# A change to a kernel

A Trainium2 kernel in raw Bass. Each change is traced through the code before it is run; then its result is given, and at the end why.

## The inputs

From the reference program:

~~~python
kernel_name = 'mk_seq_preln_d1_jaxref_r8_d6c5cf'
~~~

The reference program's inputs, by name, type and shape:

~~~text
L0_attn_x: float32 [16, 256, 128]
L0_attn_w_qkv: float32 [384, 128]
L0_attn_b_qkv: float32 [384]
L0_attn_w_proj: float32 [128, 128]
L0_attn_b_proj: float32 [128]
L0_ffn_Wqkv: float32 [6, 128, 3072]
L0_ffn_q_scale: float32 [6, 64]
L0_ffn_k_scale: float32 [6, 64]
L0_ffn_Wo: float32 [6, 1024, 128]
L0_ffn_ln_g: float32 [6, 128]
L0_ffn_ln_b: float32 [6, 128]
L0_ffn_W1: float32 [6, 128, 682]
L0_ffn_b1: float32 [6, 682]
L0_ffn_W2: float32 [6, 341, 128]
L0_ffn_b2: float32 [6, 128]
~~~

## The kernel

This version passes the check below. Parts that the changes do not touch are left out, as marked.

~~~python
from contextlib import ExitStack
import numpy as np
import concourse.bass as bass
from concourse import mybir
ALU = mybir.AluOpType
ACT = mybir.ActivationFunctionType
F32 = mybir.dt.float32
BF16 = mybir.dt.bfloat16
I32 = mybir.dt.int32
AX_X = mybir.AxisListType.X
P = 128
SEQS, N_TOK, DIM = 16, 256, 128
TOKENS = SEQS * N_TOK
DEPTH = 6
HEADS, DIM_HEAD = 16, 64
INNER = HEADS * DIM_HEAD
DIM_INNER = int(DIM * 4 * 2 / 3)
HEAD_DIM0 = DIM // HEADS
SCALE0 = HEAD_DIM0 ** -0.5
QK_SCALE = 8.0
WINDOW = 32
BLOCK_Q = 64
BLOCK_K = BLOCK_Q + WINDOW
BLOCKS = N_TOK // BLOCK_Q
PADDED = N_TOK + WINDOW
QUADS = 8
UNIT = 512
UNITS = TOKENS // UNIT
LN_EPS = 1e-5
RSQRT_MAGIC = 1597463007.0
NEWTON_OPS = 11
FIRST_N = 2
F_CHUNKS = [(c * P, min(P, DIM_INNER - c * P)) for c in range(-(-DIM_INNER // P))]
NF = len(F_CHUNKS)
DEEP_STEPS = [
    ([("PJ", 0)], [("PJ", 1)], []),
    ([("PJ", 2)], [("PJ", 3)], []),
    ([("PJ", 4)], [], [("V", 0)]),
    ([("PJ", 5)], [("V", 1)], [("V", 2)]),
    ([("PJ", 6)], [("TK", 0)], [("V", 3)]),
    ([("PJ", 7)], [("TQ", 0), ("TK", 1)], [("V", 4)]),
    ([("TQ", 1)], [("TK", 2), ("TQ", 2)], [("V", 5)]),
    ([("TK", 3)], [("V", 6), ("TQ", 3)], [("V", 7)]),
]
FIRST_STEPS = [
    ([("Q", 0)], [], []), ([("K", 0)], [], []), ([], [], [("V0", 0)]), ([], [], [("V0", 1)]),
    ([], [], [("V0", 2)]), ([], [], [("V0", 3)]), ([], [], []), ([], [], []),
]
STEPS = QUADS
EXP_LAG, PT_LAG, PV_LAG = 1, 2, 3
PROJECT_STEP = 3
INPUT_STEP = 4
DRAIN = PROJECT_STEP + 1
class Geometry:
    def __init__(self, first):
        self.first = first
        self.steps = FIRST_STEPS if first else DEEP_STEPS
        order = [item for step in self.steps for place in step for item in place]
        assert len(order) % 3 == 0
        self.order = order
        self.index = {item: j for j, item in enumerate(order)}
        self.act_index = {item: j for j, item in enumerate(i for i in order if i[0] != "V0")}
        self.dve_index = {item: j for j, item in enumerate(i for i in order if i[0] not in ("V", "Q", "K"))}
        self.acts, self.dves = len(self.act_index), len(self.dve_index)
        self.items = len(order)
        self.quads_per_out = 4 if first else 2
        self.outs = QUADS // self.quads_per_out
        self.chunks = 1 if first else INNER // P
        self.lead = WINDOW // 2 if first else WINDOW
class Buffers:
    pass
def counts(e, n, pers):
    if isinstance(n, int):
        c = {per: n * per for per in pers}
    else:
        c = {per: (e.snap(n * per) if per > 1 else n) for per in pers}
    return c, {per: v - per for per, v in c.items()}, {per: v + per for per, v in c.items()}
def bf16_parts_matmul(e, out, stat, moving, start, stop, skip=False):
    (sh, sl), (mh, ml) = stat, moving
    e.matmul(out, sh, mh, start=start, stop=False, skip_group_check=skip)
    e.matmul(out, sh, ml, start=False, stop=False, skip_group_check=skip)
    return e.matmul(out, sl, mh, start=False, stop=stop, skip_group_check=skip)
def rsqrt_op(e, i, x, y, a, src, floor, scale):
    if i == 0:
        return e.tensor_scalar(x, src, floor, scale, ALU.max, ALU.mult)
    if i == 1:
        return e.tensor_scalar(y.bitcast(I32), x.bitcast(I32), -0.5, RSQRT_MAGIC, ALU.mult, ALU.add)
    if i % 3 == 2:
        return e.tensor_tensor(a, y, y, ALU.mult)
    if i % 3 == 0:
        return e.scalar_tensor_tensor(a, a, -0.5, x, ALU.mult, ALU.mult)
    return e.scalar_tensor_tensor(y, a, 1.5, y, ALU.add, ALU.mult)
def quad_heads(g, m):
    t, quad = divmod(m, 4)
    if g.first:
        return t, 32 * quad, 32, [(r, 4 * quad + r) for r in range(4)]
    half, odd = divmod(quad, 2)
    return t, 64 * odd, 64, [(4 * half + j, 8 * half + 2 * j + odd) for j in range(4)]
class AttentionSems:
    def __init__(self, ctx, nc, tag):
        def sem(name):
            return ctx.enter_context(nc.semaphore(f"{tag}_{name}"))
        self.x_hi = sem("x_hi")
        self.x_lo = sem("x_lo")
        self.work_full = sem("work_full")
        self.work_read = sem("work_read")
        self.work_free = sem("work_free")
        self.rotated = sem("rotated")
        self.newton = sem("newton")
        self.k_scaled = sem("k_scaled")
        self.scores = sem("scores")
        self.row_max = sem("row_max")
        self.neg_max = sem("neg_max")
        self.exps = sem("exps")
        self.recip = sem("recip")
        self.probs = sem("probs")
        self.pt_full = sem("pt_full")
        self.pt_copied = sem("pt_copied")
        self.pv_full = sem("pv_full")
        self.out_hi = sem("out_hi")
        self.out_lo = sem("out_lo")
        self.proj_full = sem("proj_full")
        self.residual = sem("residual")
def pe_credit(e, g, s):
    e.sem_inc(s.work_full, FIRST_N * g.items)
    e.sem_inc(s.scores, FIRST_N * 8)
    e.sem_inc(s.pt_full, FIRST_N * 8)
    e.sem_inc(s.pv_full, FIRST_N * 8)
    e.sem_inc(s.proj_full, FIRST_N)
def act_credit(e, g, s):
    e.sem_inc(s.x_hi, FIRST_N * 2)
    e.sem_inc(s.work_read, FIRST_N * g.acts)
    e.sem_inc(s.exps, FIRST_N * 8)
    e.sem_inc(s.pt_copied, FIRST_N * 8)
    e.sem_inc(s.out_hi, FIRST_N * g.outs)
def dve_credit(e, g, s):
    e.sem_inc(s.x_lo, FIRST_N * 2)
    e.sem_inc(s.work_free, FIRST_N * g.dves)
    e.sem_inc(s.newton, FIRST_N * 2 * NEWTON_OPS)
    e.sem_inc(s.row_max, FIRST_N * 8)
    e.sem_inc(s.neg_max, FIRST_N * 8)
    e.sem_inc(s.recip, FIRST_N * 8)
    e.sem_inc(s.out_lo, FIRST_N * g.outs)
    e.sem_inc(s.residual, FIRST_N)
def pool_credit(e, g, s):
    e.sem_inc(s.rotated, FIRST_N * 8)
    e.sem_inc(s.k_scaled, FIRST_N * 4)
    e.sem_inc(s.probs, FIRST_N * 8)
def pe_item(e, g, s, b, item, c, nxt):
    kind, u = item
    j = g.index[item]
    bank = b.work[j % 3]
    before = g.order[j - 3]
    if before in g.dve_index:
        e.wait_ge(s.work_free, c[g.dves] + g.dve_index[before] + 1 - (g.dves if j < 3 else 0))
    else:
        e.wait_ge(s.work_read, c[g.acts] + g.act_index[before] + 1 - (g.acts if j < 3 else 0))
    if kind == "PJ":
        isq, t, half = u // 4, (u % 4) // 2, u % 2
        col = (0 if isq else INNER) + 512 * half
        tok = slice(g.lead + P * t, g.lead + P * (t + 1))
        for k, (xp, wp) in enumerate([(b.xh, b.wh), (b.xh, b.wl), (b.xl, b.wh)]):
            mm = e.matmul(bank[:, :], xp[:, nxt, tok], wp[:, col:col + 512], start=(k == 0), stop=(k == 2))
    elif kind == "V":
        blk, half = divmod(u, 2)
        col = 2 * INNER + 512 * half
        tok = slice(BLOCK_Q * blk, BLOCK_Q * blk + BLOCK_K)
        for k, (xp, wp) in enumerate([(b.xh, b.wh), (b.xh, b.wl), (b.xl, b.wh)]):
            mm = e.matmul(bank[0:BLOCK_K, :], xp[:, nxt, tok], wp[:, col:col + 512], start=(k == 0), stop=(k == 2))
    elif kind in ("TQ", "TK"):
        if kind == "TQ":
            e.wait_ge(s.rotated, c[8] + 4 + u + 1)
            src = b.rot[:, 4 + u, :]
        else:
            e.wait_ge(s.k_scaled, c[4] + u + 1)
            src = b.rot[:, u, :]
        for p in range(4):
            mm = e.transpose(bank[:, P * p:P * (p + 1)], src[:, P * p:P * (p + 1)], b.ident[:, :])
    elif kind in ("Q", "K"):
        col = 0 if kind == "Q" else DIM
        tok = slice(g.lead, g.lead + N_TOK)
        mm = e.matmul(bank[:, 0:N_TOK], b.w0[:, col:col + P], b.x0[:, nxt, tok], start=True, stop=True)
    else:
        tok = slice(BLOCK_Q * u, BLOCK_Q * u + BLOCK_K)
        mm = e.matmul(bank[0:BLOCK_K, 0:DIM], b.x0[:, nxt, tok], b.w0[:, 2 * DIM:3 * DIM], start=True, stop=True)
    mm.then_inc(s.work_full, 1)
def pe_scores(e, g, s, b, m, c, par):
    t, row, rows, heads = quad_heads(g, m)
    bank = b.scores[m % 2]
    e.wait_ge(s.exps, c[8] + m - 1)
    if m == 0 and g.first:
        e.wait_ge(s.work_read, c[g.acts] + g.acts)
    elif m == 0:
        e.wait_ge(s.work_free, c[g.dves] + max(g.dve_index[(k, u)] for k in ("TQ", "TK") for u in (0, 1)) + 1)
    elif m == 4 and not g.first:
        e.wait_ge(s.work_free, c[g.dves] + g.dves)
    mask = b.maskb[:, b.mask_of(g, t), :].unsqueeze(1).broadcast_to([P, 4, BLOCK_K])
    e.matmul(bank[:, 0:4 * BLOCK_K].rearrange("p (h k) -> p h k", h=4), b.identb[:, :], mask,
             start=True, stop=False, skip_group_check=True)
    r = slice(row, row + rows)
    for k in range(2):
        blk = 2 * t + k
        for j, (slot, _) in enumerate(heads):
            qs = slice(P * t + BLOCK_Q * k, P * t + BLOCK_Q * (k + 1))
            ks = slice(BLOCK_Q * blk, BLOCK_Q * blk + BLOCK_K)
            out = bank[64 * k:64 * k + 64, BLOCK_K * j:BLOCK_K * (j + 1)]
            stop = k == 1 and j == 3
            if g.first:
                last = e.matmul(out, b.q0[r, par, slot, qs], b.k0[r, par, ks], start=False, stop=stop, skip_group_check=True)
            else:
                last = bf16_parts_matmul(e, out, (b.qh[r, par, slot, qs], b.ql[r, par, slot, qs]),
                                         (b.kh[r, par, slot, ks], b.kl[r, par, slot, ks]), False, stop, skip=True)
    last.then_inc(s.scores, 1)
def pe_transpose_probs(e, g, s, b, m, c):
    e.wait_ge(s.probs, c[8] + m + 1)
    e.wait_ge(s.pt_copied, c[8] + m - 1)
    if m == 2:
        e.wait_ge(s.residual, c[1] + 0)
    for j in range(4):
        mm = e.transpose(b.pt[m % 2][0:BLOCK_K, P * j:P * (j + 1)], b.probs[:, m % 4, j, :], b.ident[:, :])
    mm.then_inc(s.pt_full, 1)
def pe_values(e, g, s, b, m, c, par):
    t, row, rows, heads = quad_heads(g, m)
    e.wait_ge(s.pt_copied, c[8] + m + 1)
    if m == 0:
        if g.first:
            e.wait_ge(s.work_free, c[g.dves] + g.dves)
        else:
            e.wait_ge(s.work_read, c[g.acts] + g.acts)
    if m % g.quads_per_out == 0:
        done = s.out_hi if g.first else s.out_lo
        e.wait_ge(done, c[g.outs] + m // g.quads_per_out)
    for k in range(2):
        blk = 2 * t + k
        for j, (slot, h) in enumerate(heads):
            probs = b.ptf[:, m % 2, P * j + BLOCK_Q * k:P * j + BLOCK_Q * (k + 1)]
            if g.first:
                col = 128 * j + row
                mm = e.matmul(b.out[row:row + 32, BLOCK_Q * k:BLOCK_Q * (k + 1)], b.v[:, par, blk, col:col + 32],
                              probs, start=(j == 0), stop=(j == 3))
            else:
                col = P * (slot % 4) + BLOCK_Q * k
                mm = e.matmul(b.out[row:row + 64, col:col + BLOCK_Q],
                              b.v[:, par, blk, DIM_HEAD * h:DIM_HEAD * (h + 1)], probs, start=True, stop=True)
    mm.then_inc(s.pv_full, 1)
def pe_project(e, g, s, b, c):
    out = b.pt[0][:, 0:N_TOK]
    if g.first:
        e.wait_ge(s.out_hi, c[g.outs] + g.outs)
        mm = e.matmul(out, b.wo0[:, :], b.ot[:, :], start=True, stop=True)
    else:
        e.wait_ge(s.out_lo, c[g.outs] + g.outs)
        for p in range(g.chunks):
            mm = bf16_parts_matmul(e, out, (b.woh[:, p, :], b.wol[:, p, :]), (b.oth[:, p, :], b.otl[:, p, :]),
                                   p == 0, p == g.chunks - 1)
    mm.then_inc(s.proj_full, 1)
def lagging(m, lag, c, cp, par, prev, cur):
    if m >= lag:
        return (m - lag, c, par) if cur else None
    return (m - lag + QUADS, cp, 1 - par) if prev else None
def pe_slot(e, g, s, b, n, par, prev, cur, nxt):
    c, cp, cn = counts(e, n, (g.items, g.acts, g.dves, 8, 4, 2, g.outs, 1))
    for m in range(STEPS if cur else DRAIN):
        places = g.steps[m] if nxt else ([], [], [])
        if nxt and m == 0:
            e.wait_ge(s.x_hi if g.first else s.x_lo, cn[2] + 2)
        for item in places[0]:
            pe_item(e, g, s, b, item, cn, 1 - par)
        if cur:
            pe_scores(e, g, s, b, m, c, par)
        quad = lagging(m, PT_LAG, c, cp, par, prev, cur)
        if quad:
            pe_transpose_probs(e, g, s, b, quad[0], quad[1])
        for item in places[1]:
            pe_item(e, g, s, b, item, cn, 1 - par)
        quad = lagging(m, PV_LAG, c, cp, par, prev, cur)
        if quad:
            pe_values(e, g, s, b, *quad)
        if prev and m == PROJECT_STEP:
            pe_project(e, g, s, b, cp)
        for item in places[2]:
            pe_item(e, g, s, b, item, cn, 1 - par)
def pe_first_items(e, g, s, b, n):
    c, _, _ = counts(e, n, (g.items, g.acts, g.dves, 8, 4, 2))
    e.wait_ge(s.x_hi if g.first else s.x_lo, c[2] + 2)
    for step in g.steps:
        for item in step[0] + step[1] + step[2]:
            pe_item(e, g, s, b, item, c, 0)
def act_input(e, g, s, b, n, seq, par):
    c, _, _ = counts(e, n, (g.items, g.acts, g.dves, 2))
    e.wait_ge(s.work_full, c[g.items] - g.items)
    if g.first:
        e.activation(b.x0[:, par, g.lead:g.lead + N_TOK], b.X[:, bass.ds(seq * N_TOK, N_TOK)], ACT.Copy).then_inc(s.x_hi, 2)
    else:
        e.activation(b.xh[0:64, par, g.lead:PADDED], b.X[0:64, bass.ds(seq * N_TOK, N_TOK)], ACT.Copy).then_inc(s.x_hi, 1)
        e.activation(b.xh[64:P, par, g.lead + 1:PADDED], b.X[64:P, bass.ds(seq * N_TOK, N_TOK - 1)], ACT.Copy).then_inc(s.x_hi, 1)
def dve_input(e, g, s, b, n, seq, par):
    if g.first:
        return
    c, _, _ = counts(e, n, (2,))
    a = g.lead
    for k, (r, d) in enumerate([(slice(0, 64), 0), (slice(64, P), 1)]):
        e.wait_ge(s.x_hi, c[2] + k + 1)
        e.tensor_tensor(b.xl[r, par, a + d:a + N_TOK], b.X[r, bass.ds(seq * N_TOK, N_TOK - d)],
                        b.xh[r, par, a + d:a + N_TOK], ALU.subtract).then_inc(s.x_lo, 1)
def act_item(e, g, s, b, item, c, nxt):
    kind, u = item
    j = g.index[item]
    bank = b.work[j % 3]
    if kind == "V0":
        return
    e.wait_ge(s.work_full, c[g.items] + j + 1)
    if kind == "PJ":
        if u >= 2:
            e.wait_ge(s.work_free, c[g.dves] + g.dve_index[("PJ", u - 2)] + 1)
        e.activation(b.sq[:, u % 2, :], bank[:, :], ACT.Square).then_inc(s.work_read, 1)
    elif kind == "V":
        blk, half = divmod(u, 2)
        e.activation(b.v[:, nxt, blk, 512 * half:512 * (half + 1)], bank[0:BLOCK_K, :], ACT.Copy).then_inc(s.work_read, 1)
    elif kind in ("TQ", "TK"):
        t, half = divmod(u, 2)
        dst, off = (b.qh, 0) if kind == "TQ" else (b.kh, g.lead)
        e.activation(dst[:, nxt, 4 * half:4 * half + 4, off + P * t:off + P * (t + 1)],
                     bank[:, :].rearrange("p (h t) -> p h t", h=4), ACT.Copy).then_inc(s.work_read, 1)
    elif kind == "Q":
        for r in range(4):
            op = e.activation(b.q0[:, nxt, r, :], bank[:, 0:N_TOK], ACT.Identity, bias=b.qbias[:, r:r + 1],
                              scale=b.rowmask[:, r:r + 1])
        op.then_inc(s.work_read, 1)
    else:
        e.activation(b.k0[:, nxt, g.lead:g.lead + N_TOK], bank[:, 0:N_TOK], ACT.Identity, bias=b.qkb[:, 1:2]).then_inc(s.work_read, 1)
def first_values(v, par, blk):
    flat = v[:, par, blk, 0:4 * (DIM + HEAD_DIM0)].rearrange("p (r x) -> p r x", r=4)
    return flat[:, :, 0:128].rearrange("p r (g y) -> p r g y", g=4)[:, :, :, 0:HEAD_DIM0]
def act_exp(e, g, s, b, m, c, par):
    t, row, rows, heads = quad_heads(g, m)
    if m == 0 and not g.first:
        e.wait_ge(s.newton, c[2 * NEWTON_OPS] + 2 * NEWTON_OPS)
    e.wait_ge(s.neg_max, c[8] + m + 1)
    e.wait_ge(s.pt_full, c[8] + m - 3)
    for j, (_, h) in enumerate(heads):
        scale = SCALE0 if g.first else b.rq[:, par, t * HEADS + h:t * HEADS + h + 1]
        op = e.activation(b.probs[:, m % 4, j, :], b.scores[m % 2][:, BLOCK_K * j:BLOCK_K * (j + 1)], ACT.Exp,
                          bias=b.nmax[:, m % 2, j:j + 1], scale=scale, accum_out=b.den[:, m % 4, j:j + 1])
    op.then_inc(s.exps, 1)
def act_copy_pt(e, g, s, b, m, c):
    e.wait_ge(s.pt_full, c[8] + m + 1)
    e.wait_ge(s.pv_full, c[8] + m - 1)
    e.activation(b.ptf[:, m % 2, :], b.pt[m % 2][0:BLOCK_K, :], ACT.Copy).then_inc(s.pt_copied, 1)
def out_views(g, b, i, part):
    t, half = divmod(i, 2)
    return (part[:, 4 * half:4 * half + 4, P * t:P * (t + 1)],
            b.out[:, :].rearrange("p (h t) -> p h t", h=4))
def act_out_hi(e, g, s, b, i, c):
    e.wait_ge(s.pv_full, c[8] + g.quads_per_out * (i + 1))
    if i == 0:
        e.wait_ge(s.proj_full, c[1] + 0)
    if g.first:
        e.activation(b.ot[:, P * i:P * (i + 1)], b.out[:, 0:P], ACT.Copy).then_inc(s.out_hi, 1)
    else:
        dst, src = out_views(g, b, i, b.oth)
        e.activation(dst, src, ACT.Copy).then_inc(s.out_hi, 1)
def out_number(g, quad):
    return quad // g.quads_per_out if (quad + 1) % g.quads_per_out == 0 else None
def act_slot(e, g, s, b, n, seq, par, prev, cur, nxt, with_input):
    c, cp, cn = counts(e, n, (g.items, g.acts, g.dves, 8, 4, 2, g.outs, 1, 2 * NEWTON_OPS))
    for m in range(STEPS if cur else DRAIN):
        places = g.steps[m] if nxt else ([], [], [])
        for item in places[0]:
            act_item(e, g, s, b, item, cn, 1 - par)
        quad = lagging(m, EXP_LAG, c, cp, par, prev, cur)
        if quad:
            act_exp(e, g, s, b, *quad)
        for item in places[1]:
            act_item(e, g, s, b, item, cn, 1 - par)
        quad = lagging(m, PT_LAG, c, cp, par, prev, cur)
        if quad:
            act_copy_pt(e, g, s, b, quad[0], quad[1])
        quad = lagging(m, PV_LAG, c, cp, par, prev, cur)
        if quad and out_number(g, quad[0]) is not None:
            act_out_hi(e, g, s, b, out_number(g, quad[0]), quad[1])
        for item in places[2]:
            act_item(e, g, s, b, item, cn, 1 - par)
        if with_input and m == INPUT_STEP:
            act_input(e, g, s, b, n + 2, seq + 2, par)
def act_first_items(e, g, s, b, n, seq):
    act_input(e, g, s, b, n, seq, 0)
    act_input(e, g, s, b, n + 1, seq + 1, 1)
    c, _, _ = counts(e, n, (g.items, g.acts, g.dves, 4, 1))
    for step in g.steps:
        for item in step[0] + step[1] + step[2]:
            act_item(e, g, s, b, item, c, 0)
def dve_item(e, g, s, b, item, c, nxt):
    kind, u = item
    j = g.index[item]
    bank = b.work[j % 3]
    if item not in g.dve_index:
        return
    if kind == "V0":
        e.wait_ge(s.work_full, c[g.items] + j + 1)
    else:
        e.wait_ge(s.work_read, c[g.acts] + g.act_index[item] + 1)
    if kind == "PJ":
        isq, t, half = u // 4, (u % 4) // 2, u % 2
        col = (0 if isq else 2 * HEADS) + HEADS * t + 8 * half
        e.tensor_reduce(b.ss[:, nxt, col:col + 8], b.sq[:, u % 2, :].rearrange("p (h d) -> p h d", h=8), AX_X, ALU.add)
        pj = bank[:, :].rearrange("p (h s d) -> p h s d", h=8, s=2)
        first = 0 if isq else 2
        cos = b.table[:, t, first, :].rearrange("p (s d) -> p s d", s=2).unsqueeze(1).broadcast_to([P, 8, 2, 32])
        sin = b.table[:, t, first + 1, :].rearrange("p (s d) -> p s d", s=2).unsqueeze(1).broadcast_to([P, 8, 2, 32])
        e.wait_ge(s.rotated, c[8] + u - 1)
        e.tensor_tensor(b.m1[:, u % 2, :].rearrange("p (h s d) -> p h s d", h=8, s=2), pj, cos, ALU.mult)
        e.tensor_tensor(b.m2[:, u % 2, :].rearrange("p (h s d) -> p h s d", h=8, s=2), pj[:, :, ::-1, :], sin,
                        ALU.mult).then_inc(s.work_free, 1)
    elif kind in ("TQ", "TK"):
        t, half = divmod(u, 2)
        hi, lo, off = (b.qh, b.ql, 0) if kind == "TQ" else (b.kh, b.kl, g.lead)
        where = (slice(None), nxt, slice(4 * half, 4 * half + 4), slice(off + P * t, off + P * (t + 1)))
        e.tensor_tensor(lo[where], bank[:, :].rearrange("p (h t) -> p h t", h=4), hi[where],
                        ALU.subtract).then_inc(s.work_free, 1)
    else:
        e.tensor_tensor(first_values(b.v, nxt, u), bank[0:BLOCK_K, 0:DIM].rearrange("p (g r d) -> p r g d", g=4, r=4),
                        b.vbias[:, :].rearrange("p (g r d) -> p r g d", g=4, r=4), ALU.add).then_inc(s.work_free, 1)
def dve_newton(e, g, s, b, i, c, nxt):
    isq, op = divmod(i, NEWTON_OPS)
    cols = slice(0, 2 * HEADS) if isq else slice(2 * HEADS, 4 * HEADS)
    if op == 0:
        last = g.dve_index[("PJ", 7 if isq else 3)]
        e.wait_ge(s.work_free, c[g.dves] + last + 1)
    e.wait_ge(s.newton, c[2 * NEWTON_OPS] + i)
    x, a = b.nx[:, cols], b.na[:, cols]
    y = b.rq[:, nxt, :] if isq else b.rk[:, :]
    scale = 1.0 / (QK_SCALE * QK_SCALE) if isq else 1.0
    rsqrt_op(e, op, x, y, a, b.ss[:, nxt, cols], 1e-24, scale).then_inc(s.newton, 1)
def dve_max(e, g, s, b, m, c, par):
    t, row, rows, heads = quad_heads(g, m)
    e.wait_ge(s.scores, c[8] + m + 1)
    e.tensor_reduce(b.rmax[:, m % 2, :], b.scores[m % 2][:, 0:4 * BLOCK_K].rearrange("p (h k) -> p h k", h=4),
                    AX_X, ALU.max).then_inc(s.row_max, 1)
    e.wait_ge(s.row_max, c[8] + m + 1)
    if g.first:
        e.tensor_scalar(b.nmax[:, m % 2, :], b.rmax[:, m % 2, :], -SCALE0, None, ALU.mult).then_inc(s.neg_max, 1)
    else:
        h0 = t * HEADS + heads[0][1]
        e.scalar_tensor_tensor(b.nmax[:, m % 2, :], b.rmax[:, m % 2, :], -1.0, b.rq[:, par, h0:h0 + 7:2],
                               ALU.mult, ALU.mult).then_inc(s.neg_max, 1)
def dve_recip(e, g, s, b, m, c):
    e.wait_ge(s.exps, c[8] + m + 1)
    e.reciprocal(b.rden[:, m % 4, :], b.den[:, m % 4, :]).then_inc(s.recip, 1)
def dve_out_lo(e, g, s, b, i, c):
    e.wait_ge(s.out_hi, c[g.outs] + i + 1)
    dst, src = out_views(g, b, i, b.otl)
    hi, _ = out_views(g, b, i, b.oth)
    e.tensor_tensor(dst, src, hi, ALU.subtract).then_inc(s.out_lo, 1)
def dve_residual(e, g, s, b, c, seq):
    e.wait_ge(s.proj_full, c[1] + 1)
    if g.first:
        x = b.X1[:, bass.ds(seq * N_TOK, N_TOK)]
        e.scalar_tensor_tensor(x, b.pt[0][:, 0:N_TOK], b.qkb[:, 2:3], x, ALU.add, ALU.add).then_inc(s.residual, 1)
    else:
        x = b.X[:, bass.ds(seq * N_TOK, N_TOK)]
        e.tensor_tensor(x, b.pt[0][:, 0:N_TOK], x, ALU.add).then_inc(s.residual, 1)
NEWTON_AT = {2: range(0, 5), 3: range(5, 11), 6: range(11, 17), 7: range(17, 22)}
def dve_slot(e, g, s, b, n, seq, par, prev, cur, nxt, with_input):
    c, cp, cn = counts(e, n, (g.items, g.acts, g.dves, 8, 4, 2, g.outs, 1, 2 * NEWTON_OPS))
    for m in range(STEPS if cur else DRAIN):
        places = g.steps[m] if nxt else ([], [], [])
        newton = list(NEWTON_AT.get(m, ())) if nxt and not g.first else []
        def step_newton():
            if newton:
                dve_newton(e, g, s, b, newton.pop(0), cn, 1 - par)
        if cur:
            dve_max(e, g, s, b, m, c, par)
        step_newton()
        for item in places[0]:
            dve_item(e, g, s, b, item, cn, 1 - par)
        step_newton()
        quad = lagging(m, EXP_LAG, c, cp, par, prev, cur)
        if quad:
            dve_recip(e, g, s, b, quad[0], quad[1])
        step_newton()
        for item in places[1]:
            dve_item(e, g, s, b, item, cn, 1 - par)
        step_newton()
        quad = lagging(m, PV_LAG, c, cp, par, prev, cur)
        if quad and not g.first and out_number(g, quad[0]) is not None:
            dve_out_lo(e, g, s, b, out_number(g, quad[0]), quad[1])
        step_newton()
        for item in places[2]:
            dve_item(e, g, s, b, item, cn, 1 - par)
        if prev and m == PROJECT_STEP:
            dve_residual(e, g, s, b, cp, seq - 1)
        if with_input and m == INPUT_STEP:
            dve_input(e, g, s, b, n + 2, seq + 2, par)
        while newton:
            step_newton()
def dve_first_items(e, g, s, b, n, seq):
    dve_input(e, g, s, b, n, seq, 0)
    dve_input(e, g, s, b, n + 1, seq + 1, 1)
    c, _, _ = counts(e, n, (g.items, g.acts, g.dves, 8, 4, 2 * NEWTON_OPS))
    for m, step in enumerate(g.steps):
        for item in step[0] + step[1] + step[2]:
            dve_item(e, g, s, b, item, c, 0)
        if not g.first:
            for i in NEWTON_AT.get(m, ()):
                dve_newton(e, g, s, b, i, c, 0)
def pool_rotate(e, g, s, b, u, c):
    e.wait_ge(s.work_free, c[g.dves] + g.dve_index[("PJ", u)] + 1)
    e.wait_ge(s.work_full, c[g.items] + g.index[("TQ", u - 4) if u >= 4 else ("TK", u)] + 1 - g.items)
    e.tensor_tensor(b.rot[:, u, :], b.m1[:, u % 2, :], b.m2[:, u % 2, :], ALU.add).then_inc(s.rotated, 1)
def pool_scale_k(e, g, s, b, u, c):
    if u == 0:
        e.wait_ge(s.newton, c[2 * NEWTON_OPS] + NEWTON_OPS)
        e.wait_ge(s.rotated, c[8] + 4)
    t, half = divmod(u, 2)
    rk = b.rk[:, t * HEADS + 8 * half:t * HEADS + 8 * half + 8].unsqueeze(2).broadcast_to([P, 8, DIM_HEAD])
    v = b.rot[:, u, :].rearrange("p (h d) -> p h d", h=8)
    e.tensor_tensor(v, v, rk, ALU.mult).then_inc(s.k_scaled, 1)
def pool_normalise(e, g, s, b, m, c):
    e.wait_ge(s.recip, c[8] + m + 1)
    p = b.probs[:, m % 4, :, :]
    e.tensor_tensor(p, p, b.rden[:, m % 4, :].unsqueeze(2).broadcast_to([P, 4, BLOCK_K]), ALU.mult).then_inc(s.probs, 1)
SCALE_K_AT = {3: (0, 1), 4: (2,), 5: (3,)}
def pool_items(e, g, s, b, m, c):
    if g.first:
        return
    for u in SCALE_K_AT.get(m, ()):
        pool_scale_k(e, g, s, b, u, c)
    for kind, u in g.steps[m][0] + g.steps[m][1] + g.steps[m][2]:
        if kind == "PJ":
            pool_rotate(e, g, s, b, u, c)
def pool_slot(e, g, s, b, n, prev, cur, nxt):
    c, cp, cn = counts(e, n, (g.items, g.acts, g.dves, 8, 4, 2 * NEWTON_OPS))
    for m in range(STEPS if cur else DRAIN):
        quad = lagging(m, EXP_LAG, c, cp, 0, prev, cur)
        if quad:
            pool_normalise(e, g, s, b, quad[0], quad[1])
        if nxt:
            pool_items(e, g, s, b, m, cn)
def pool_first_items(e, g, s, b, n):
    c, _, _ = counts(e, n, (g.items, g.acts, g.dves, 8, 4, 2 * NEWTON_OPS))
    for m in range(STEPS):
        pool_items(e, g, s, b, m, c)
def sequences(e, first_n, slot):
    slot(first_n, 0, 0, False, True, True, True)
    with e.Fori(0, (SEQS - 4) // 2) as i:
        for k in range(2):
            seq = e.snap(i * 2 + k + 1)
            slot(e.snap(first_n + seq), seq, 1 - k, True, True, True, True)
    for seq in range(SEQS - 3, SEQS + 1):
        slot(first_n + seq, seq, seq % 2, True, seq < SEQS, seq < SEQS - 1, seq < SEQS - 2)
def pe_attention(e, g, s, b, n):
    pe_first_items(e, g, s, b, n)
    sequences(e, n, lambda n, seq, par, prev, cur, nxt, inp: pe_slot(e, g, s, b, n, par, prev, cur, nxt))
def act_attention(e, g, s, b, n):
    act_first_items(e, g, s, b, n, 0)
    sequences(e, n, lambda n, seq, par, prev, cur, nxt, inp: act_slot(e, g, s, b, n, seq, par, prev, cur, nxt, inp))
def dve_attention(e, g, s, b, n):
    dve_first_items(e, g, s, b, n, 0)
    sequences(e, n, lambda n, seq, par, prev, cur, nxt, inp: dve_slot(e, g, s, b, n, seq, par, prev, cur, nxt, inp))
def pool_attention(e, g, s, b, n):
    pool_first_items(e, g, s, b, n)
    sequences(e, n, lambda n, seq, par, prev, cur, nxt, inp: pool_slot(e, g, s, b, n, prev, cur, nxt))
class FfnSems:
    def __init__(self, ctx, nc, tag):
        def sem(name):
            return ctx.enter_context(nc.semaphore(f"{tag}_{name}"))
        self.shifted = sem("shifted")
        self.mean = sem("mean")
        self.centred = sem("centred")
        self.squares = sem("squares")
        self.variance = sem("variance")
        self.newton = sem("newton")
        self.diag = sem("diag")
        self.rstd = sem("rstd")
        self.normed = sem("normed")
        self.affine = sem("affine")
        self.up_full = sem("up_full")
        self.gelu = sem("gelu")
        self.gated = sem("gated")
        self.down_full = sem("down_full")
        self.residual = sem("residual")
def pe_ffn_credit(e, s):
    e.sem_inc(s.mean, UNITS)
    e.sem_inc(s.variance, UNITS)
    e.sem_inc(s.rstd, UNITS)
    e.sem_inc(s.up_full, NF * UNITS)
    e.sem_inc(s.down_full, UNITS)
def act_ffn_credit(e, s):
    e.sem_inc(s.shifted, UNITS)
    e.sem_inc(s.affine, UNITS)
    e.sem_inc(s.gelu, NF * UNITS)
def dve_ffn_credit(e, s):
    e.sem_inc(s.centred, UNITS)
    e.sem_inc(s.newton, NEWTON_OPS + 1)
    e.sem_inc(s.diag, UNITS)
    e.sem_inc(s.normed, UNITS)
    e.sem_inc(s.gated, NF * UNITS)
    e.sem_inc(s.residual, UNITS)
def pool_ffn_credit(e, s):
    e.sem_inc(s.squares, UNITS)
def unit(a, u):
    return a[:, bass.ds(u * UNIT, UNIT)]
def norm_source(b, plain, u):
    return unit(b.X1, u) if plain else b.xs[:, u % 2, :]
def stats_act(e, s, b, layer):
    base = layer * UNITS + UNITS
    for u in range(UNITS):
        e.wait_ge(s.centred, base + u - 1)
        e.activation(b.xs[0:64, u % 2, :], b.X[0:64, u * UNIT:(u + 1) * UNIT], ACT.Copy)
        dst = b.xs[64:P, u % 2, :].rearrange("p (q t) -> p q t", t=N_TOK)
        src = b.X[64:P, u * UNIT:(u + 1) * UNIT].rearrange("p (q t) -> p q t", t=N_TOK)
        e.activation(dst[:, :, 1:N_TOK], src[:, :, 0:N_TOK - 1], ACT.Copy).then_inc(s.shifted, 1)
def stats_pe(e, s, b, base, plain):
    for u in range(UNITS + 1):
        if u < UNITS:
            if not plain:
                e.wait_ge(s.shifted, base + u + 1)
            e.wait_ge(s.centred, base + u - 1)
            e.matmul(b.bank[u % 2][:, :], b.inv_dim[:, :], norm_source(b, plain, u), start=True, stop=True).then_inc(s.mean, 1)
        if u >= 1:
            e.wait_ge(s.squares, base + u)
            for t in range(4):
                v = 4 * (u - 1) + t
                mm = e.matmul(b.bank[2][:, v:v + 1], b.sqc[:, (u - 1) % 2, P * t:P * (t + 1)], b.inv_dim[:, 0:1],
                              start=True, stop=True)
            mm.then_inc(s.variance, 1)
def stats_dve(e, s, b, base, plain):
    for u in range(UNITS):
        e.wait_ge(s.mean, base + u + 1)
        if u == 0:
            e.wait_ge(s.normed, base + 0)
        e.tensor_tensor(unit(b.xc, u), norm_source(b, plain, u), b.bank[u % 2][:, :], ALU.subtract).then_inc(s.centred, 1)
def stats_pool(e, s, b, base):
    for u in range(UNITS):
        e.wait_ge(s.centred, base + u + 1)
        e.wait_ge(s.variance, base + u - 1)
        e.tensor_tensor(b.sqc[:, u % 2, :], unit(b.xc, u), unit(b.xc, u), ALU.mult).then_inc(s.squares, 1)
def rstd_dve(e, s, b, base, base_newton):
    e.wait_ge(s.variance, base + UNITS)
    e.tensor_scalar(b.var[:, :], b.bank[2][:, 0:4 * UNITS], LN_EPS, None, ALU.add).then_inc(s.newton, 1)
    for i in range(NEWTON_OPS):
        e.wait_ge(s.newton, base_newton + i + 1)
        rsqrt_op(e, i, b.nx[:, 0:32], b.rstd[:, :], b.na[:, 0:32], b.var[:, :], 0.0, 1.0).then_inc(s.newton, 1)
def norm_dve_diag(e, s, b, base, base_newton, u, par):
    e.wait_ge(s.newton, base_newton + NEWTON_OPS + 1)
    e.wait_ge(s.rstd, base - 1)
    e.tensor_tensor(b.diag[:, par, :, :], b.ident[:, :].unsqueeze(1).broadcast_to([P, 4, P]),
                    b.rstd[:, bass.ds(u * 4, 4)].unsqueeze(2).broadcast_to([P, 4, P]), ALU.mult).then_inc(s.diag, 1)
def norm_pe(e, s, b, base, par):
    e.wait_ge(s.diag, base + 1)
    e.wait_ge(s.normed, base - 1)
    e.matmul(b.bank[7 * par][:, :], b.ones[:, :], b.diag[:, par, :, :].rearrange("p a b -> p (a b)"), start=True, stop=True).then_inc(s.rstd, 1)
def norm_dve(e, s, b, base, u, par, dst):
    e.wait_ge(s.rstd, base + 1)
    e.tensor_tensor(unit(dst, u), unit(b.xc, u), b.bank[7 * par][:, :], ALU.mult).then_inc(s.normed, 1)
def affine_act(e, s, b, base, base3, u, par):
    e.wait_ge(s.normed, base + 1)
    e.wait_ge(s.up_full, base3 - NF)
    e.activation(b.xn[:, par, :], unit(b.xc, u), ACT.Identity, bias=b.vec[:, 1:2], scale=b.vec[:, 0:1]).then_inc(s.affine, 1)
def up_pe(e, s, b, base, base3, par):
    e.wait_ge(s.affine, base + 1)
    for c, (at, size) in enumerate(F_CHUNKS):
        ring = (par + c) % 2
        e.wait_ge(s.gated, base3 + c - 1)
        for k, off in enumerate((DIM_INNER, 0)):
            mm = e.matmul(b.bank[1 + 2 * ring + k][0:size, :], b.w1[:, off + at:off + at + size], b.xn[:, par, :],
                          start=True, stop=True)
        mm.then_inc(s.up_full, 1)
def gelu_act(e, s, b, base3, par):
    for c, (at, size) in enumerate(F_CHUNKS):
        ring = (par + c) % 2
        e.wait_ge(s.up_full, base3 + c + 1)
        e.wait_ge(s.gated, base3 + c - 1)
        e.activation(b.ge[0:size, ring, :], b.bank[1 + 2 * ring][0:size, :], ACT.Gelu,
                     bias=b.vec[0:size, 5 + c:6 + c]).then_inc(s.gelu, 1)
def gate_dve(e, s, b, base, base3, par):
    e.wait_ge(s.down_full, base - 1)
    for c, (at, size) in enumerate(F_CHUNKS):
        ring = (par + c) % 2
        e.wait_ge(s.gelu, base3 + c + 1)
        e.scalar_tensor_tensor(b.h[0:size, par, c, :], b.bank[2 + 2 * ring][0:size, :], b.vec[0:size, 2 + c:3 + c],
                               b.ge[0:size, ring, :], ALU.add, ALU.mult).then_inc(s.gated, 1)
def down_pe(e, s, b, base, base3, par):
    e.wait_ge(s.gated, base3 + NF)
    e.wait_ge(s.residual, base - 1)
    for c, (at, size) in enumerate(F_CHUNKS):
        mm = e.matmul(b.bank[5 + par][:, :], b.w2[0:size, c, :], b.h[0:size, par, c, :], start=(c == 0), stop=(c == NF - 1))
    mm.then_inc(s.down_full, 1)
def down_dve(e, s, b, base, u, par):
    e.wait_ge(s.down_full, base + 1)
    x = unit(b.X, u)
    e.scalar_tensor_tensor(x, b.bank[5 + par][:, :], b.vec[:, 8:9], x, ALU.add, ALU.add).then_inc(s.residual, 1)
def ffn_units(e, base, step):
    def at(u):
        return e.snap(base + u), e.snap(base * NF + u * NF)
    for u in (-2, -1, 0):
        step(u, u % 2, at, u)
    with e.Fori(0, (UNITS - 4) // 2) as i:
        for k in range(2):
            step(e.snap(i * 2 + k + 1), 1 - k, at, 1)
    for u in range(UNITS - 3, UNITS + 1):
        step(u, u % 2, at, u)
def pe_ffn(e, s, b, base):
    def step(u, par, at, k):
        if 0 <= k < UNITS:
            up_pe(e, s, b, *at(u), par)
        if k + 2 < UNITS:
            norm_pe(e, s, b, at(e.snap(u + 2))[0], par)
        if k >= 1:
            down_pe(e, s, b, *at(e.snap(u - 1)), 1 - par)
    ffn_units(e, base, step)
def act_ffn(e, s, b, base):
    def step(u, par, at, k):
        if 0 <= k + 1 < UNITS:
            v = e.snap(u + 1)
            affine_act(e, s, b, *at(v), v, 1 - par)
        if 0 <= k < UNITS:
            gelu_act(e, s, b, at(u)[1], par)
    ffn_units(e, base, step)
def dve_ffn(e, s, b, base, base_newton):
    def step(u, par, at, k):
        if 0 <= k + 1 < UNITS:
            v = e.snap(u + 1)
            norm_dve(e, s, b, at(v)[0], v, 1 - par, b.xc)
        if k + 2 < UNITS:
            v = e.snap(u + 2)
            norm_dve_diag(e, s, b, at(v)[0], base_newton, v, par)
        if 0 <= k < UNITS:
            gate_dve(e, s, b, *at(u), par)
        if k >= 1:
            v = e.snap(u - 1)
            down_dve(e, s, b, at(v)[0], v, 1 - par)
    ffn_units(e, base, step)
def build(nc, x_t, w0, wo0, vec0, vbias, masks, ident, inv_dim, ones, rope, rowmask, wqkv, qks, wo, w1, w2, vecs, out_t):
    with ExitStack() as ctx:
        def sb(name, shape, dt=F32):
            return ctx.enter_context(nc.sbuf_tensor(name, shape, dt))
        def sem(name):
            return ctx.enter_context(nc.semaphore(name))
        b = Buffers()
        b.bank = [ctx.enter_context(nc.psum_tensor(f"bank{i}", [P, 512], F32)) for i in range(8)]
# ... lines 743 to 745 left out
        W_ATT = 3 * INNER + INNER
# ... lines 747 to 800 left out
        def pair(a, at, n=2):
            return a[:, at:at + n * UNIT].rearrange("p (s t) -> p s t", s=n)
# ... lines 803 to 817 left out
            def _(sp):
                for dst, src in loads:
                    sp.dma_start(dst, src).then_inc(loaded, 16)
            @block.gpsimd
            def _(pool):
                pool.memset(kbuf[:, :], 0.0)
                pool.memset(xbuf[:, :], 0.0)
            @block.vector
            def _(dve):
                dve.wait_ge(loaded, 16 * len(loads))
                dve.tensor_copy(b.identb[:, :], b.ident[:, :])
                dve.tensor_copy(b.maskb[:, :, :], maskf)
                dve.tensor_tensor(b.qbias[:, :], b.rowmask[:, :], b.qkb[:, 0:1].broadcast_to([P, 4]), ALU.mult)
        def load_attention_weights(sp, layer):
            sp.dma_start(watt_f[:, 0:3 * INNER], wqkv[layer, :, :].rearrange("a p d -> p (a d)")).then_inc(att_loaded, 16)
            sp.dma_start(watt_f[:, 3 * INNER:].rearrange("p (c d) -> p c d", c=INNER // P),
                         wo[layer, :, :].rearrange("a (c p) d -> p (a c) d", p=P)).then_inc(att_loaded, 16)
            sp.dma_start(qks_sb[:, :, :], qks[layer, :, :, :].rearrange("a p k d -> p (a k) d")).then_inc(att_loaded, 16)
        def load_ffn_weights(sp, layer):
            sp.dma_start(wffn[:, 0:2 * DIM_INNER], w1[layer, :, :].rearrange("a p d -> p (a d)")).then_inc(ffn_loaded, 16)
            sp.dma_start(b.w2, w2[layer, :, :].rearrange("a (c p) d -> p (a c) d", p=P)).then_inc(ffn_loaded, 16)
        w_hi, w_ready = sem("w_hi"), sem("w_ready")
        def split_weights(pool, layer):
            pool.wait_ge(att_loaded, layer * 48 + 48)
            if not isinstance(layer, int):
                pool.wait_ge(s1.residual, layer * SEQS + FIRST_N)
            pool.tensor_tensor(b.table[:, :, :, :], rope_sb[:, :, :, :],
                               qks_sb[:, :, :].unsqueeze(1).broadcast_to([P, 2, 4, DIM_HEAD]), ALU.mult)
            pool.tensor_copy(watt[0][:, :], watt_f[:, :]).then_inc(w_hi, 1)
            pool.wait_ge(w_hi, layer + 1)
            pool.tensor_tensor(watt[1][:, :], watt_f[:, :], watt[0][:, :], ALU.subtract).then_inc(w_ready, 1)
# ... lines 849 to 852 left out
                def _(pe):
                    pe_ffn_credit(pe, s)
                    stats_pe(pe, s, b, UNITS, True)
                    for u in range(UNITS):
                        norm_pe(pe, s, b, UNITS + u, u % 2)
                @block.scalar
                def _(act):
                    act.sem_inc(s.squares, UNITS)
                    for u in range(UNITS):
                        act.wait_ge(s.centred, UNITS + u + 1)
                        act.wait_ge(s.variance, UNITS + u - 1)
                        act.activation(b.sqc[:, u % 2, :], unit(b.xc, u), ACT.Square).then_inc(s.squares, 1)
                if with_split:
                    @block.gpsimd
                    def _(pool):
                        split_weights(pool, 0)
                @block.vector
                def _(dve):
                    dve_ffn_credit(dve, s)
                    stats_dve(dve, s, b, UNITS, True)
                    rstd_dve(dve, s, b, UNITS, NEWTON_OPS + 1)
                    norm_dve_diag(dve, s, b, UNITS, NEWTON_OPS + 1, 0, 0)
                    for u in range(UNITS):
                        if u + 1 < UNITS:
                            norm_dve_diag(dve, s, b, UNITS + u + 1, NEWTON_OPS + 1, u + 1, (u + 1) % 2)
                        norm_dve(dve, s, b, UNITS + u, u, u % 2, b.X)
# ... lines 879 to 881 left out
            def _(dve):
                dve.memset(vbuf[:, :], 0.0)
# ... lines 884 to 886 left out
            def _(sp):
                load_attention_weights(sp, bass.ds(0, 1))
            @block.tensor
            def _(pe):
                pe_credit(pe, g0, s0)
                pe_attention(pe, g0, s0, b, FIRST_N)
            @block.scalar
            def _(act):
                act_credit(act, g0, s0)
                act_attention(act, g0, s0, b, FIRST_N)
            @block.vector
            def _(dve):
                dve_credit(dve, g0, s0)
                dve_attention(dve, g0, s0, b, FIRST_N)
            @block.gpsimd
            def _(pool):
                pool_credit(pool, g0, s0)
                pool_attention(pool, g0, s0, b, FIRST_N)
# ... lines 905 to 910 left out
            def _(dve):
                dve.memset(kbuf[:, :], 0.0)
                dve.memset(xbuf[:, :], 0.0)
        with nc.Block() as block:
            @block.sync
            def _(sp):
                with sp.Fori(0, DEPTH - 1) as l:
                    sp.wait_ge(f1.residual, l * UNITS + UNITS)
                    load_ffn_weights(sp, bass.ds(l, 1))
                    sp.wait_ge(w_ready, l + 1)
                    load_attention_weights(sp, bass.ds(l + 1, 1))
                sp.wait_ge(f1.residual, DEPTH * UNITS)
                load_ffn_weights(sp, bass.ds(DEPTH - 1, 1))
            @block.tensor
            def _(pe):
                pe_credit(pe, g1, s1)
                pe_ffn_credit(pe, f1)
                with pe.Fori(0, DEPTH) as l:
                    pe.wait_ge(w_ready, l + 1)
                    pe_attention(pe, g1, s1, b, pe.snap(l * SEQS + FIRST_N))
                    base = pe.snap(l * UNITS + UNITS)
                    stats_pe(pe, f1, b, base, False)
                    pe.wait_ge(ffn_loaded, l * 32 + 32)
                    pe_ffn(pe, f1, b, base)
            @block.scalar
            def _(act):
                act_credit(act, g1, s1)
                act_ffn_credit(act, f1)
                with act.Fori(0, DEPTH) as l:
                    act.wait_ge(f1.residual, l * UNITS + UNITS)
                    act_attention(act, g1, s1, b, act.snap(l * SEQS + FIRST_N))
                    act.wait_ge(s1.residual, l * SEQS + SEQS + FIRST_N)
                    act.activation(b.xs[64:P, :, :].rearrange("p s (q t) -> p (s q) t", t=N_TOK)[:, :, 0:1],
                                   b.ident[64:P, 0:4].unsqueeze(2), ACT.Copy, scale=0.0).then_inc(xs_zero, 1)
                    stats_act(act, f1, b, l)
                    act.wait_ge(vec_ready, l + 1)
                    act_ffn(act, f1, b, act.snap(l * UNITS + UNITS))
# ... lines 948 to 963 left out
            def _(pool):
                pool_credit(pool, g1, s1)
                pool_ffn_credit(pool, f1)
                with pool.Fori(0, DEPTH - 1) as l:
                    pool_attention(pool, g1, s1, b, pool.snap(l * SEQS + FIRST_N))
                    stats_pool(pool, f1, b, pool.snap(l * UNITS + UNITS))
                    split_weights(pool, pool.snap(l + 1))
                pool_attention(pool, g1, s1, b, (DEPTH - 1) * SEQS + FIRST_N)
                stats_pool(pool, f1, b, DEPTH * UNITS)
# ... lines 973 to 975 left out
            def _(dve):
                for u in range(UNITS):
                    dve.tensor_tensor(unit(b.X1, u), unit(b.X1, u), unit(b.X, u), ALU.add).then_inc(summed, 1)
            @block.sync
            def _(sp):
                for u in range(UNITS):
                    sp.wait_ge(summed, u + 1)
                    sp.dma_start(unit(out_t, u), unit(b.X1, u)).then_inc(stored, 16)
                sp.wait_ge(stored, 16 * UNITS)
# ... lines 985 to 1016 left out
def kernel(L0_attn_x, L0_attn_w_qkv, L0_attn_b_qkv, L0_attn_w_proj, L0_attn_b_proj, L0_ffn_Wqkv,
# ... lines 1018 to 1021 left out
    def arr(a):
        return np.ascontiguousarray(np.asarray(a))
# ... lines 1024 to 1047 left out
    args = {k: nc.dram_tensor(f"in_{k}", v.shape, mybir.dt.from_np(v.dtype), kind="ExternalInput").ap()
            for k, v in arrays.items()}
    out = nc.dram_tensor("out_t", (DIM, TOKENS), F32, kind="ExternalOutput").ap()
# ... lines 1051 to 1054 left out
~~~

## The check

Each version is built for the chip and then run in the instruction-level simulator with its race detector on. The run must end, and the outputs must be finite and agree with the reference within bounds. A version can fail by a data race, a semaphore race, a deadlock, NaN or inf, wrong values, a read of memory that it has not written, or a refusal by the build. The simulator fills memory that was never written with NaN and refuses most reads of bytes that still belong to an earlier tile.

## Change 1, to the kernel above

~~~diff
--- before.py
+++ after.py
@@ -35,21 +35,21 @@
 DEEP_STEPS = [
     ([("PJ", 0)], [("PJ", 1)], []),
     ([("PJ", 2)], [("PJ", 3)], []),
-    ([("PJ", 4)], [], [("V", 0)]),
-    ([("PJ", 5)], [("V", 1)], [("V", 2)]),
-    ([("PJ", 6)], [("TK", 0)], [("V", 3)]),
+    ([("PJ", 4)], [], []),
+    ([("PJ", 5)], [("TK", 0)], [("V", 0), ("V", 1)]),
+    ([("PJ", 6)], [("V", 2)], [("V", 3)]),
     ([("PJ", 7)], [("TQ", 0), ("TK", 1)], [("V", 4)]),
     ([("TQ", 1)], [("TK", 2), ("TQ", 2)], [("V", 5)]),
     ([("TK", 3)], [("V", 6), ("TQ", 3)], [("V", 7)]),
 ]
 FIRST_STEPS = [
-    ([("Q", 0)], [], []), ([("K", 0)], [], []), ([], [], [("V0", 0)]), ([], [], [("V0", 1)]),
-    ([], [], [("V0", 2)]), ([], [], [("V0", 3)]), ([], [], []), ([], [], []),
+    ([("Q", 0)], [], []), ([("K", 0)], [], []), ([], [], []), ([], [], [("V0", 0)]),
+    ([], [], [("V0", 1)]), ([], [], [("V0", 2)]), ([], [], [("V0", 3)]), ([], [], []),
 ]
 STEPS = QUADS
-EXP_LAG, PT_LAG, PV_LAG = 1, 2, 3
-PROJECT_STEP = 3
-INPUT_STEP = 4
+EXP_LAG, PT_LAG, PV_LAG = 1, 3, 4
+PROJECT_STEP = 4
+INPUT_STEP = 5
 DRAIN = PROJECT_STEP + 1
 class Geometry:
     def __init__(self, first):
@@ -460,7 +460,7 @@
     else:
         x = b.X[:, bass.ds(seq * N_TOK, N_TOK)]
         e.tensor_tensor(x, b.pt[0][:, 0:N_TOK], x, ALU.add).then_inc(s.residual, 1)
-NEWTON_AT = {2: range(0, 5), 3: range(5, 11), 6: range(11, 17), 7: range(17, 22)}
+NEWTON_AT = {1: range(0, 2), 2: range(2, 11), 6: range(11, 17), 7: range(17, 22)}
 def dve_slot(e, g, s, b, n, seq, par, prev, cur, nxt, with_input):
     c, cp, cn = counts(e, n, (g.items, g.acts, g.dves, 8, 4, 2, g.outs, 1, 2 * NEWTON_OPS))
     for m in range(STEPS if cur else DRAIN):
@@ -520,7 +520,7 @@
     e.wait_ge(s.recip, c[8] + m + 1)
     p = b.probs[:, m % 4, :, :]
     e.tensor_tensor(p, p, b.rden[:, m % 4, :].unsqueeze(2).broadcast_to([P, 4, BLOCK_K]), ALU.mult).then_inc(s.probs, 1)
-SCALE_K_AT = {3: (0, 1), 4: (2,), 5: (3,)}
+SCALE_K_AT = {3: (0,), 4: (1, 2), 5: (3,)}
 def pool_items(e, g, s, b, m, c):
     if g.first:
         return
~~~

### Trace

1. The diff, hunk by hunk.
- `DEEP_STEPS`: `V0` and `V1` move to the last place of step 3, `TK0` moves to step 3, `V2` to step 4. This alters `g.index`, `act_index`, `dve_index`, the banks `b.work[j % 3]` and the writes of `b.v`.
- `FIRST_STEPS`: the four `V0` items move from steps 2..5 to 3..6, order unchanged; touches `b.v` and `work_free`.
- `PT_LAG` 3, `PV_LAG` 4, `PROJECT_STEP` 4, `INPUT_STEP` 5, so `DRAIN` 5; touches `b.probs`, `b.pt`, `b.ptf`, `b.out`, `pt_full`, `pt_copied`, `pv_full`, `proj_full`, `residual`.
- `NEWTON_AT`: Newton ops 0 and 1 go to step 1, ops 2..10 to step 2; touches `work_free` and `newton` on VectorE.
- `SCALE_K_AT`: scale 1 moves from step 3 to step 4; touches `k_scaled` and `b.rot`.

No tensor, shape or operand is new. The buffer definitions are partly left out and are not guessed at.

2. Counts. The deep order is PJ0..PJ5 (j = 0..5), TK0 6, V0 7, V1 8, PJ6 9, V2 10, V3 11, PJ7 12, TQ0 13, TK1 14, V4 15, TQ1 16, TK2 17, TQ2 18, V5 19, TK3 20, V6 21, TQ3 22, V7 23. That is 24 items, so the assert holds. `dves` = 8 PJ + 4 TQ + 4 TK = 16, and `dve_index[("PJ", 3)]` = 3. The first geometry keeps 6 items.

3. First-layer attention runs earlier, so the new lags are tested there. TensorE step m issues scores(m), transpose(m-3), values(m-4). Does the four-deep `b.probs` ring survive the longer lag? `act_exp` for quad q waits `pt_full >= c[8] + m - 3`, which is transpose(q-4). ScalarE reaches exp(q) at step q+1, and TensorE issues transpose(q-4) at step q-1. TensorE scores(m) needs exp(m-2), from ScalarE step m-1, which needs a transpose from TensorE step m-3. Every edge points backwards, and the wait guards the overwrite.

4. `b.ptf` and `b.pt`, two deep. `act_copy_pt(q)` sits at ScalarE step q+3 and waits `pv_full >= c[8] + m - 1`, which is values(q-2) at TensorE step q+2. values(q) at TensorE step q+4 waits `pt_copied >= c[8] + m + 1`. transpose(q) at step q+3 waits for the copy of q-2, made at ScalarE step q+1. No cycle arises.

5. Does `pe_project`, writing `b.pt[0]`, collide with a transpose? At step 4 TensorE issues transpose(1) into `pt[1]`, then values(0), which waited `pt_copied >= c[8] + 1`, so `pt[0]` has been copied out. The projection follows. transpose(2) at step 5 carries `if m == 2: e.wait_ge(s.residual, c[1] + 0)`, and `dve_residual` runs at VectorE step 4. In the drain slot values(7) of the previous sequence is at step 3 and the projection at step 4, inside `DRAIN` = 5; values(6) waited for the last copy from `pt[0]`. The projection needs the last `out_hi`, issued at ScalarE step 3 behind exp(2), which needs only VectorE step 2. Ordered throughout.

6. `b.v[:, 1 - par]` is read by the previous sequence's values(4..7) at steps 0..3. The first new write belongs to `("V0", 0)`, whose matmul is in `places[2]` of step 3, after values(7). VectorE waits `work_full >= c[g.items] + j + 1` for that matmul. The Trainium skill, "PSUM — Partial Sum Buffer", states that matmuls start and complete in program order, so values(7) is finished by then. The deep `V0` and `V1` stand in the same place, with ScalarE waiting on `work_full` in `act_item`. The hazard is closed by that wait.

7. `act_input` at step 5 waits `work_full >= c[g.items] - g.items` for n+2, meaning all items of sequence n are complete. TensorE needs the input only at step 0 of the next slot. `act_out_hi(0)` at step 7 waits on `proj_full` from step 4. The first-layer block therefore ends.

8. Deep layer 0, prologue. `dve_first_items` issues a step's items before that step's Newton ops: step 1 gives PJ2, PJ3, then op 0. With n = 2, op 0 waits `work_free >= 32 + 3 + 1` = 36; the credit of 32 plus PJ0..PJ3 makes 36. Step 2 gives PJ4 and ops 2..10, so `newton` reaches 44 + 11. GpSimd rotates 0..4, then scale 0 waits for `newton >= 55` and `rotated >= 16 + 4`; both come. TK0 on TensorE follows, then PJ6. VectorE PJ6 needs `rotated >= 16 + 5`, PJ7 needs 16 + 6 (rotate 5, GpSimd step 3). TK1 needs scale 1 at GpSimd step 4, ahead of rotate 6. The prologue finishes with `work_free` = 32 + 16 = 48.

9. Deep slot for sequence 0: `slot(first_n, 0, 0, False, True, True, True)`, n = 2, `cn[16]` = 32 + 16 = 48. Does the order of step 8 hold in `dve_slot`? The loop body reads:
`if cur: dve_max(...)`, then `step_newton()`, then `for item in places[0]: dve_item(...)`.
Step 0 has no Newton ops; VectorE issues PJ0 and PJ1 of the next sequence, and `work_free` goes to 49, then 50. At step 1 `newton = [0, 1]`. After `dve_max(1)` the first `step_newton()` calls `dve_newton(0)`: `isq` = 0, `op` = 0, `last` = 3, and
`e.wait_ge(s.work_free, c[g.dves] + last + 1)` asks for 48 + 3 + 1 = 52.

10. Who can lift `work_free` from 50 to 52? Its increments are `dve_credit` and the `.then_inc(s.work_free, 1)` lines in `dve_item`, all on VectorE. PJ2 is `places[0]` and PJ3 is `places[1]` of step 1, both issued after this wait in the same instruction stream. In the passing version op 0 sat at step 2, behind both. Now VectorE waits for two increments that only its own later instructions make, whatever the timing of the other engines.

11. What do the others do meanwhile? TensorE issues PJ2, scores(1) and PJ3. PJ3 (j = 3) waits for PJ0's bank, `work_free >= 49`, which is met. PJ4 waits for 50, also met. PJ5 would need 51. ScalarE PJ2 and PJ3 wait for 49 and 50 before reusing `b.sq`, and PJ4 waits for 51 and stops. exp(2) needs `neg_max` from VectorE step 2, never issued. GpSimd normalise(0) waits on `recip`, which VectorE issues after the blocked wait. Each access up to there is guarded by an unchanged wait.

12. Remaining place, briefly: `SCALE_K_AT` still covers 0..3 in order, and each TK u has its `k_scaled >= c[4] + u + 1` wait. The run would not reach these in a slot.

13. Weighing. The first-layer block and the deep prologue close on the waits quoted in steps 3 to 8, and no earlier race was found. The self-wait of steps 9 and 10 is certain on every schedule and is met in step 1 of the first deep slot of layer 0. The forecast is a deadlock: VectorE stuck on `work_free >= 52` with the semaphore at 50, and the other engines stalling behind it.

Verdict before the run: it deadlocks (chance of passing: 2 in 100).

### Result

The version deadlocked.

~~~text
DeadlockException: Deadlock detected!
simulate(): machine quiescent with 13 timeline(s) still parked — deadlock:
  Core 0: DVE waits for an instruction of its own.
  The program has branches, so an instruction said to be still to come may never run.
  Core 0: DVE is stuck at I-9084 (RegisterAlu, just before kernel.py:85): deep_work_free (Sem145) is 50 and must be >= 52. DVE I-8864 (TensorTensor, kernel.py:413) adds 1 on each pass of its loop, and DVE is stuck in that loop at I-9084; 95 more instructions would add to it.
  Core 0: ACT is stuck at I-7272 (Activation, kernel.py:316): deep_work_free (Sem145) is 50 and must be >= 51. DVE I-8864 (TensorTensor, kernel.py:413) adds 1 on each pass of its loop, and DVE is stuck in that loop at I-9084; 95 more instructions would add to it.
  Core 0: PL is stuck at I-11056 (TensorTensor, kernel.py:522): deep_recip (Sem153) is 16 and must be >= 17. DVE I-9101 (Reciprocal, kernel.py:449) would add 1, b
~~~

## Trying a fix

Steps 9 and 10 found it: VectorE is stuck on `deep_work_free` at 50, needing 52, and ScalarE's 51 hangs on it. Op 0 must follow PJ3, while ops through 10 must precede TK0 of step 3, whose scaled keys need them. Only step 2 satisfies both.

~~~diff
--- before.py
+++ after.py
@@ -461,5 +461,5 @@
         x = b.X[:, bass.ds(seq * N_TOK, N_TOK)]
         e.tensor_tensor(x, b.pt[0][:, 0:N_TOK], x, ALU.add).then_inc(s.residual, 1)
-NEWTON_AT = {1: range(0, 2), 2: range(2, 11), 6: range(11, 17), 7: range(17, 22)}
+NEWTON_AT = {2: range(0, 11), 6: range(11, 17), 7: range(17, 22)}
 def dve_slot(e, g, s, b, n, seq, par, prev, cur, nxt, with_input):
     c, cp, cn = counts(e, n, (g.items, g.acts, g.dves, 8, 4, 2, g.outs, 1, 2 * NEWTON_OPS))
~~~

At step 2 op 0 follows PJ2 and PJ3, so `work_free` reaches 52 before its wait. All eleven ops end within step 2, so GpSimd's scale 0 and TK0 can follow at step 3. Ops 11 to 21 remain behind PJ7. The later slots, bank reuse and drain have not run; their waits traced backwards show no cycle. A hidden race, perhaps resting on left-out buffers, is the main remaining risk. Chance of passing: 88 in 100.

The patched version passed the check.

The pass confirms that op 0 at step 2 cures the wait, and the later deep slots now run; no chip run was made. Given up are ops 0 and 1 at step 1; the change's other hunks stay. Ops 8 to 10 could not wait until step 3, because `dve_first_items` issues TK0 of that step before the step's Newton ops, and the prologue would stop there. The failing run had already taken the first-layer block through its drain and reused the `b.work` banks in the deep prologue, so "The later slots, bank reuse and drain have not run" holds only of the later deep slots and the deep drain.

## Why change 1 failed

The rule comes from the code: a wait cannot be met by increments that the same engine issues after it. The same wait stands in the original kernel, protected by op 0 sitting at step 2, behind PJ3. The prologue escapes because `dve_first_items` issues a step's items before its Newton ops. A chip would hang too (not run): the Trainium skill, "PSUM — Partial Sum Buffer", states that the VectorE queue is strict FIFO.

The trace in hindsight. Steps 9 and 10 decided it. One clause of step 5 is false: exp(2) does not need only VectorE step 2, since `act_exp` also waits `pt_full >= c[8] + m - 3`, the previous sequence's transpose(6) at TensorE step 1. That edge points backwards, so the step's conclusion stands.

The message confirms step 11's stalls of ScalarE and GpSimd. The failing run bears out the conclusions of steps 3 to 8 as far as it went: the first-layer block and the deep prologue ended with no race reported. In a deep slot it reached neither `V0` and `V1` of step 6 nor the `SCALE_K_AT` of step 12. The patched version keeps both and passed, so the simulator has now run them in deep slots.

Those steps rested on buffer definitions that are left out, such as the depths of `b.probs` and `b.ptf`, taken from the indices `m % 4` and `m % 2`.

To carry over. When a schedule table moves an operation, check each wait that it makes or feeds against the issue order of its engine: if the increments that a wait needs come from the same engine, they must be issued before the wait. Check the steady loop and the prologue separately, since they can order a step's work differently.
